# A change to a kernel

A Trainium2 kernel in raw Bass. Each change is traced through the code before it is run; then its result is given, and at the end why.

## The inputs

From the reference program:

~~~python
kernel_name = 'mk_vit_tower_cls_d1_tok_img768_r4_720362'
~~~

The reference program's inputs, by name, type and shape:

~~~text
x: float32 [16, 3, 96, 96]
cls_tok: float32 [1, 1, 192]
L0_tok_W_emb: float32 [768, 192]
L0_tok_b_emb: float32 [192]
L0_tok_pos_embedding: float32 [1, 37, 192]
L0_tok_cls_token: float32 [1, 1, 192]
L0_attn_qkv_w: float32 [576, 192]
L0_attn_out_w: float32 [192, 192]
L0_attn_anchor_q: float32 [1, 12, 192]
L0_attn_w_local: float32 []
L0_attn_w_stride: float32 []
L0_attn_w_global: float32 []
L0_ffn_Wg: float32 [192, 8]
L0_ffn_W1: float32 [8, 192, 768]
L0_ffn_b1: float32 [8, 768]
L0_ffn_W2: float32 [8, 768, 192]
L0_ffn_b2: float32 [8, 192]
~~~

## The kernel

This version passes the check below. Parts that the changes do not touch are left out, as marked.

~~~python
from contextlib import ExitStack
import numpy as np
import concourse.bass as bass
from concourse import mybir
F32 = mybir.dt.float32
F32R = mybir.dt.float32r
I32 = mybir.dt.int32
U32 = mybir.dt.uint32
ALU = mybir.AluOpType
ACT = mybir.ActivationFunctionType
AX = mybir.AxisListType
IMAGES = 16
# ... lines 13 to 19 left out
GROUPS = -(-IMAGES // PER)
# ... lines 21 to 31 left out
E, DF = 8, 768
# ... lines 33 to 35 left out
REGION = -(-TOK // SLOTS)
EXTRA = (TOP * TOK - 1) // SLOTS
TILES = E + EXTRA
EMPTY = E * REGION
PASS = DF // 2
AHEAD = 4
WARM = 30
HEAD = 128
TAIL = D - HEAD
WIDE = D + TAIL
ROW = WIDE + 2
DIRECT = GROUPS - 3
REPEATS = ((0, 1, 2), (3, 4, 5), (6, 7))
# ... lines 49 to 54 stand in the diff
def group(g):
    n = min(PER, IMAGES - PER * g)
    return g * GTOK, n * SEQ, n
CONSTS = {
    "ident": (128, 128),
    "band": (GTOK + 1, GTOK),
    "blk": (HALF, HALF),
    "ablk": (HA, HALF),
    "parity": (HALF, 2),
    "pair": (HALF, TW),
    "vmask": (GTOK, 2 * PER),
    "strided": (GTOK, GTOK),
    "tri": (GTOK, E * E),
# ... lines 68 to 115 left out
def build(nc, x, cls_tok, w_emb, b_emb, pos_emb, cls0, qkv_w, out_w, anchor_q, w_loc, w_str, w_glo,
# ... lines 117 to 120 left out
    with ExitStack() as ctx:
# ... lines 122 to 127 left out
        psum = ctx.enter_context(nc.psum_tensor("ps", [128, 8, 512], F32))
        ps = [psum[:, i, :] for i in range(8)]
# ... lines 130 to 137 left out
        ones = sb("ones", [128, 256])
# ... lines 139 to 177 left out
        qktok = sb("qktok", [GTOK + 1, KS, 2 * D])
# ... lines 179 to 241 left out
        before = const("before")
# ... lines 243 to 252 left out
        w1_in = sem("w1_in")
# ... lines 254 to 291 left out
        dv = sem("dv")
# ... lines 293 to 301 left out
        dv_embedded = sem("dv_embedded")
        dv_moments = sem("dv_moments")
        dv_features = sem("dv_features")
# ... lines 305 to 308 left out
        dv_windows = sem("dv_windows")
        dv_h2 = sem("dv_h2")
        dv_top = sem("dv_top")
        dv_logits = sem("dv_logits")
        dv_places = sem("dv_places")
# ... lines 314 to 337 left out
        ac_exp = sem("ac_exp")
        ac_v = sem("ac_v")
        ac_keys_turned = sem("ac_keys_turned")
        ac_local_queries = sem("ac_local_queries")
        ac_strided_queries = sem("ac_strided_queries")
        ac_global_queries = sem("ac_global_queries")
        ac_from_anchors = sem("ac_from_anchors")
# ... lines 345 to 379 left out
        def halves_of(bank, n):
            return bank.rearrange("p (i t) -> p i t", i=2)[:, :, 0:n]
# ... lines 382 to 389 left out
        def attention_over(engine):
            engine.wait_ge(pe_heads, GROUPS)
        @block.sync
        def _(sp):
# ... lines 394 to 413 left out
            for e in range(0, E, 2):
                sp.dma_start(w1s[:, e:e + 2, 0], w1[e:e + 2, 0:HEAD].rearrange("e p f -> p e f")).then_inc(w1_in, 16)
                sp.dma_start(w1s[0:TAIL, e:e + 2, 1], w1[e:e + 2, HEAD:D].rearrange("e p f -> p e f")).then_inc(w1_in, 16)
# ... lines 417 to 431 left out
            attention_over(sp)
# ... lines 433 to 454 left out
            for g in range(GROUPS):
                t0, n, _ = group(g)
                sp.wait_ge(dv_first, g + 1)
                sp.dma_start(sums[t0:t0 + n, :], first[0:n, g, :]).then_inc(sums_in, 16)
            for e in REPEATS[2]:
                repeat_high(e)
            sp.wait_ge(dv_tab, 1)
            for j in range(NS, TILES):
                sp.wait_ge(pe_tile_turned, j - NS + 1)
                sp.wait_ge(added, 16 * (j - NS + 1))
                load_tile(j)
            sp.wait_ge(added, 16 * TILES)
            flat = out.rearrange("b s d -> (b s) d")
            sp.dma_start(flat.rearrange("(q r) c -> q (r c)", q=IMAGES),
                         sums[0:TOK].rearrange("(q r) c -> q (r c)", q=IMAGES)).then_inc(out_done, 16)
            sp.wait_ge(out_done, 16)
        @block.tensor
        def _(pe):
# ... lines 473 to 478 stand in the diff
            def turn_patches(k):
                for wh in range(2):
                    u = 2 * k + wh
                    if wh:
                        pe.wait_ge(ac_patch_rows, k // 2 + 1)
                    else:
                        pe.wait_ge(dv_patch_rows, k // 2 + 1)
                    if u >= 4:
                        pe.wait_ge(ac_patches if wh else dv_patches, k - 1)
                    for w in range(3):
                        last = pe.transpose(ps[u % 4][:, w * ROWS:(w + 1) * ROWS],
                                            xr[:, 3 * wh + w, 8 * k:8 * k + 8, :].rearrange("p y x -> p (y x)"),
                                            ident[0:ROWS, 0:ROWS])
                    last.then_inc(pe_patch_turned, 1)
            def embed_part(g, k):
                t0, n, _ = group(g)
                ins = pe.matmul(ps[6 + g % 2][0:n, 0:D], xT[:, k, t0:t0 + n], wemb[:, k, :],
# ... lines 496 to 506 left out
            for k in range(KCH):
                turn_patches(k)
                if k == 1:
                    hold_clock(ps[4], 10)
                if k >= 2:
                    first_parts(k - 2)
                if k == 3:
                    hold_clock(ps[4], 4)
# ... lines 515 to 531 left out
            def turn_anchors():
# ... lines 533 to 541 left out
                for i in range(2):
                    anchors = aqT[:, i].rearrange("p h d -> p (h d)")
                    pe.transpose(ps[5][0:HALF, i * HA:(i + 1) * HA], anchors, ident[0:HA, 0:HA])
                    last = pe.matmul(ps[5][0:GTOK, 160 + i * HALF:160 + (i + 1) * HALF], ones[0:HA, 0:GTOK], anchors,
                                     start=True, stop=True)
                last.then_inc(pe_weights_turned, 1)
            def embed(g):
                pe.wait_ge(dv_embedded, g - 1)
                for k in range(KCH):
                    embed_part(g, k)
            def xhat_turn(g):
                t0, n, _ = group(g)
                pe.wait_ge(ac_xhat, g + 1)
                if g >= 4:
                    pe.wait_ge(dv_embedded, GROUPS)
# ... lines 557 to 564 left out
            hold_clock(ps[1], 2)
            xhat_turn(0)
            hold_clock(ps[1], 2)
            def project_qkv(g):
                t0, n, _ = group(g)
# ... lines 570 to 575 left out
                elif g == 1:
                    pe.wait_ge(dv_features, 1)
                if g >= 1:
                    pe.wait_ge(ac_keys_turned, g)
                for i in range(2):
                    k = HALF + 1 - i
                    last = pe.matmul(ps[2][0:n, 0:2 * D], xhT[0:k, i, t0:t0 + n], wT[0:k, i, 0:2 * D],
                                     start=(i == 0), stop=(i == 1))
                last.then_inc(pe_qk, 1)
                for i in range(2):
                    last = pe.matmul(ps[3][0:n, 0:D], xhT[0:HALF, i, t0:t0 + n], wT[0:HALF, i, 2 * D:3 * D],
                                     start=(i == 0), stop=(i == 1))
                last.then_inc(pe_v, 1)
# ... lines 589 to 595 stand in the diff
            def outputs(g, i):
                t0, n, imgs = group(g)
                w = n
                pe.wait_ge(dv_keys_values, g + 1)
                pe.wait_ge(dv_windows, 2 * g + 2)
                pe.wait_ge(gp_head_values, 2 * (g + 1))
                pe.wait_ge(ac_from_anchors, g + 1)
                if g >= 1:
                    pe.wait_ge(ac_heads, g)
                else:
                    pe.wait_ge(ac_xhat_turned, GROUPS)
                for a in range(2):
                    for r in range(PAIRS):
                        hh = i * HH + 2 * r + a
                        pe.matmul(ps[7][TW * r:TW * (r + 1), i * GTOK:i * GTOK + w], vexp[0:n, g % 2, hh, :],
                                  at[0:n, g % 2, hh, 0:w], start=(a == 0), stop=False, skip_group_check=True)
                for kind in range(2):
                    for b in range(imgs):
                        cols = slice(b * SEQ, (b + 1) * SEQ)
                        for r in range(PAIRS):
                            rows = slice(TW * r, TW * (r + 1))
                            last = pe.matmul(ps[7][rows, i * GTOK + b * SEQ:i * GTOK + (b + 1) * SEQ],
                                             kvb[rows, g % 2, i, kind * PER + b, :], qx[rows, g % 2, kind, i, cols],
                                             start=False, stop=(kind == 1 and b == imgs - 1), skip_group_check=True)
                if i == 1:
                    last.then_inc(pe_heads, 1)
            def key_sums(g):
                t0, n, _ = group(g)
                pe.wait_ge(dv_features, g + 1)
                if g >= 1:
                    pe.wait_ge(dv_key_sums, g)
                else:
# ... lines 628 to 633 stand in the diff
                t0, n, imgs = group(g)
                pe.wait_ge(ac_v, g + 1)
                for i in range(2):
                    keys = ktok[0:n, g % KS, i * HALF:(i + 1) * HALF]
                    c = i * (GTOK + PER)
                    pe.transpose(ps[3][0:HALF, c:c + n], keys, ident[0:n, 0:n])
                    last = pe.matmul(ps[3][0:HALF, c + n:c + n + imgs], keys, vmask[0:n, PER:PER + imgs], start=True, stop=True)
                last.then_inc(pe_keys_turned, 1)
            def turn_queries(g):
                t0, n, imgs = group(g)
                pe.wait_ge(dv_queries, g + 1)
                pe.wait_ge(dv_features, min(g + 2, GROUPS))
                for kind in range(2):
                    for i in range(2):
                        c = (2 * kind + i) * GTOK
                        last = pe.transpose(ps[2][0:HALF, c:c + n], qsc[0:n, g % 2, kind, i * HALF:(i + 1) * HALF],
                                            ident[0:n, 0:n])
# ... lines 651 to 658 stand in the diff
                last.then_inc(pe_queries_turned, 1)
            def through_anchors(g):
                t0, n, imgs = group(g)
                pe.wait_ge(ac_global_queries, g + 1)
                pe.wait_ge(ac_keys_turned, g + 1)
                if g == 0:
# ... lines 665 to 672 stand in the diff
                for i in range(2):
                    last = pe.matmul(ps[0][0:HA, 256 + i * PER:256 + i * PER + imgs], aq[:, i, :], kT[:, g % 3, i, n:n + imgs],
                                     start=True, stop=True)
                last.then_inc(pe_on_anchors, 1)
            def keys_values(g):
                n = group(g)[1]
                pe.wait_ge(gp_masked_values, 2 * (g + 1))
                if g >= 1:
                    pe.wait_ge(dv_windows, 2 * g)
                for i in range(2):
                    for r in range(PAIRS):
                        c = i * HALF + r * TW
                        last = pe.matmul(ps[5][TW * r:TW * (r + 1), i * KV:(i + 1) * KV], ktok[0:n, g % KS, c:c + TW],
                                         vm[0:n, g % 2, i, r].rearrange("p k c -> p (k c)"), start=True, stop=True)
                last.then_inc(pe_keys_values, 1)
            def scores(g, i):
                t0, n, _ = group(g)
                if i == 0:
                    pe.wait_ge(ac_keys_turned, g + 1)
# ... lines 692 to 699 stand in the diff
                    pe.wait_ge(dv_windows, 2 * g + 1)
                for r in range(PAIRS):
                    rows = slice(TW * r, TW * (r + 1))
                    last = pe.matmul(psum[0:n, 4 + r, 0:2 * n], kT[rows, g % 3, i, 0:n], qlb[rows, g % 2, i, :, 0:n],
                                     start=True, stop=True)
                last.then_inc(pe_scores, 1)
            def from_anchors(g):
                t0, n, _ = group(g)
                pe.wait_ge(dv_anchored, g + 1)
                for i in range(2):
                    last = pe.matmul(ps[0][0:HALF, i * GTOK:i * GTOK + n], aqT[:, i].rearrange("p h d -> p (h d)"),
                                     qas[:, g % 2, i, 0:n], start=True, stop=True)
                last.then_inc(pe_from_anchors, 1)
# ... lines 713 to 719 stand in the diff
                    last = pe.transpose(ps[1][0:HALF, i * GTOK:i * GTOK + n],
                                        row[0:n, g, 0, i * HALF:(i + 1) * HALF], ident[0:n, 0:n])
                last.then_inc(pe_x2_turned, 1)
            def logits(g):
                t0, n, _ = group(g)
                pe.wait_ge(ac_x2_turned, g + 1)
                for i in range(2):
                    last = pe.matmul(ps[1][0:n, 256:256 + E], x2T[:, g % 2, i, 0:n], wgs[:, i, :],
                                     start=(i == 0), stop=(i == 1))
                last.then_inc(pe_logits, 1)
# ... lines 730 to 736 stand in the diff
                pe.matmul(ps[4][0:n, 0:E], ones[0:GTOK, 0:n], run[:, g, :], start=False, stop=True).then_inc(pe_places, 1)
            def turn_combine(gs):
                pe.wait_ge(dv_combine, gs[-1] + 1)
                if gs[0] == 0:
                    pe.wait_ge(dv_windows, 2 * GROUPS)
                else:
                    pe.wait_ge(ac_combine_turned, 1)
                for g in gs:
                    n = group(g)[1]
                    last = pe.transpose(ps[5][0:E, (g - gs[0]) * GTOK:(g - gs[0]) * GTOK + n], comb[0:n, g, :], ident[0:n, 0:n])
                last.then_inc(pe_combine_turned, 1)
            def output_biases(gs):
                pe.wait_ge(ac_combine_turned, 1 if gs[0] == 0 else 2)
                if gs[0] == 0:
                    pe.wait_ge(dv_windows, 2 * GROUPS)
                    pe.wait_ge(ac_heads, GROUPS)
                else:
                    pe.wait_ge(dv_places, GROUPS)
                for g in gs:
# ... lines 756 to 836 stand in the diff
                    pe.wait_ge(dv_x_low, j - 1)
                pe.transpose(ps[j % 2][:, 0:SLOTS], xs[:, j % NS, 0:HEAD], ident)
                pe.transpose(ps[j % 2][:, SLOTS:2 * SLOTS],
                             xs[:, j % NS, HEAD:WIDE],
                             ident).then_inc(pe_tile_turned, 1)
            def of_expert(weights, expert):
                return weights[:, bass.ds(expert, 1)].rearrange("p e f -> p (e f)")
            def hidden(j, expert):
                pe.wait_ge(ac_x_high, j + 1)
                pe.wait_ge(dv_x_low, j + 1)
                for c in range(2):
                    if j >= 1:
# ... lines 849 to 912 left out
        def _(ve):
            links = [0]
            def link(ins):
                links[0] += 1
                ins.then_inc(dv, 1)
                ve.wait_ge(dv, links[0])
            ve.memset(ones[:], 1.0).then_inc(dv_one, 1)
# ... lines 920 to 958 left out
            def embedded(g):
                n = group(g)[1]
                ve.wait_ge(pe_embedded, g + 1)
                ve.tensor_tensor(h[0:n, g, :], ps[6 + g % 2][0:n, 0:D], hbase[0:n, :], ALU.add).then_inc(dv_embedded, 1)
                ve.wait_ge(dv_embedded, g + 1)
                moments(g, n, h[0:n, g, :])
            embedded(0)
            embedded(1)
            blend_from_largest()
            def features(g):
                t0, n, _ = group(g)
                src = ps[2][0:n, 0:2 * D]
                ve.wait_ge(pe_qk, g + 1)
                ve.wait_ge(ac_exp, g + 1)
# ... lines 973 to 986 stand in the diff
                link(ve.reciprocal(den[0:n], den[0:n]))
                if g >= 2:
                    ve.wait_ge(pe_queries_turned, 2 * (g - 1))
                ve.tensor_tensor(qsc[0:n, g % 2].rearrange("p a (h d) -> p a h d", d=HD),
                                 qtok[0:n, g % KS, :].rearrange("p (h d) -> p h d", d=HD).unsqueeze(1).broadcast_to([n, 3, HEADS, HD]),
                                 den[0:n].unsqueeze(3).broadcast_to([n, 3, HEADS, HD]), ALU.mult).then_inc(dv_queries, 1)
            def over_anchors(g):
                t0, n, imgs = group(g)
                r = reca[:, g % 2, :, 0:imgs]
                ve.wait_ge(pe_on_anchors, g + 1)
                link(ve.tensor_scalar(r, ps[0][0:HA, 256:256 + 2 * PER].rearrange("p (i b) -> p i b", i=2)[:, :, 0:imgs],
                                      EPS_DEN, None, ALU.max))
# ... lines 999 to 1012 left out
            def windows(g, i):
                t0, n, _ = group(g)
                ve.wait_ge(pe_scores, 2 * g + i + 1)
                ve.tensor_tensor(at[0:n, g % 2, HH * i:HH * (i + 1), 0:n].rearrange("p (r a) s -> p r a s", a=2),
                                 psum[0:n, 4:7, 0:2 * n].rearrange("p r (a s) -> p r a s", a=2),
                                 bandw[0:n, 0:n].unsqueeze(1).unsqueeze(1).broadcast_to([n, PAIRS, 2, n]),
                                 ALU.mult).then_inc(dv_windows, 1)
            def residual(g):
                t0, n, _ = group(g)
                ve.wait_ge(pe_projected, g + 1)
                ve.tensor_tensor(h[0:n, g, :], ps[0][0:n, 0:D], h[0:n, g, :], ALU.add).then_inc(dv_h2, 1)
                ve.wait_ge(dv_h2, g + 1)
                moments(g, n, h[0:n, g, :])
            def take_logits(g):
                n = group(g)[1]
                ve.wait_ge(pe_logits, g + 1)
                ve.tensor_copy(logit[0:n, g, :], ps[1][0:n, 256:256 + E]).then_inc(dv_logits, 1)
                ve.wait_ge(dv_logits, g + 1)
            def take_places(g):
                n = group(g)[1]
                ve.wait_ge(pe_places, g + 1)
                ve.tensor_copy(slot[0:n, g, :], ps[4][0:n, 0:E]).then_inc(dv_places, 1)
                ve.wait_ge(dv_places, g + 1)
            def route(g, found):
# ... lines 1037 to 1040 left out
                if g >= DIRECT:
                    search.then_inc(dv_logits, 1)
                    ve.wait_ge(dv_logits, g + 1)
# ... lines 1044 to 1051 left out
            def route_kept(g):
                route(g, logit[0:group(g)[1], g, :])
            def route_direct(g):
                ve.wait_ge(pe_logits, g + 1)
                route(g, ps[1][0:group(g)[1], 256:256 + E])
            def shares(g):
                n = group(g)[1]
                ve.wait_ge(ac_weight_exp, g + 1)
                link(ve.tensor_scalar(share[0:n, g, 1:2], share[0:n, g, 0:1], 1.0, None, ALU.add))
                link(ve.reciprocal(row[0:n, g, 0, WIDE:WIDE + 1], share[0:n, g, 1:2]))
                ve.wait_ge(gp_row, g + 1)
                link(ve.tensor_tensor(row[0:n, g, 1, WIDE:WIDE + 1], row[0:n, g, 0, WIDE:WIDE + 1], share[0:n, g, 0:1], ALU.mult))
            def send(g, placed):
                n = group(g)[1]
                choose = ve.tensor_tensor(pick[0:n], sel[0:n, g], placed.unsqueeze(1).broadcast_to([n, TOP, E]), ALU.mult)
                if g >= DIRECT:
                    choose.then_inc(dv_places, 1)
                    ve.wait_ge(dv_places, g + 1)
# ... lines 1070 to 1072 left out
                    ve.tensor_reduce(index[0:n, g, :], pick[0:n], AX.X, ALU.add).then_inc(dv_row, 1)
            def send_kept(g):
                send(g, slot[0:group(g)[1], g, :])
            def send_direct(g):
                ve.wait_ge(pe_places, g + 1)
                send(g, ps[4][0:group(g)[1], 0:E])
            def combine(g):
                n = group(g)[1]
                link(ve.tensor_scalar(part[0:n], sel[0:n, g, 0, :], row[0:n, g, 0, WIDE:WIDE + 1], None, ALU.mult))
                ve.scalar_tensor_tensor(comb[0:n, g, :], sel[0:n, g, 1, :], row[0:n, g, 1, WIDE:WIDE + 1], part[0:n],
                                        ALU.mult, ALU.add).then_inc(dv_combine, 1)
                ve.wait_ge(dv_combine, g + 1)
            ve.wait_ge(gp_route_zero, 3)
# ... lines 1086 to 1092 stand in the diff
                    blend_masks()
# ... lines 1094 to 1143 stand in the diff
            send_direct(GROUPS - 1)
            combine(GROUPS - 1)
            attention_over(ve)
            link(ve.tensor_scalar(xend[TAIL:BIAS_LO], ones[TAIL:BIAS_LO, 0:2].unsqueeze(2).broadcast_to([BIAS_LO - TAIL, 2, SLOTS]),
                                  0.0, None, ALU.mult))
            for r in (TAIL, BIAS_LO):
                link(ve.tensor_copy(xend[r:r + 1], ones[r:r + 1, 0:2].unsqueeze(2).broadcast_to([1, 2, SLOTS])))
            def weights_low(e):
                ve.wait_ge(ac_w1_high, e + 1)
                ve.tensor_tensor(w1lo[:, e, 0], w1s[:, e, 0], w1hi[:, e, 0].bitcast(F32), ALU.subtract)
                ve.tensor_tensor(w1lo[0:TAIL, e, 1], w1s[0:TAIL, e, 1], w1hi[0:TAIL, e, 1].bitcast(F32),
                                 ALU.subtract).then_inc(dv_w1_low, 1)
            ve.wait_ge(pe_counts, 1)
# ... lines 1157 to 1160 left out
            count, start, end, rest = (tiles[:, k, :] for k in range(4))
            link(ve.tensor_tensor(full[:], counts[:].unsqueeze(2).broadcast_to([1, E, REGION - 1]),
                                  const("full").rearrange("p (e r) -> p e r", e=E), ALU.is_gt))
            link(ve.tensor_reduce(count, full[:], AX.X, ALU.add))
            link(ve.tensor_tensor(ge[:, 0, 0:E, :], count.unsqueeze(1).broadcast_to([1, E, E]),
                                  tri[0:1].rearrange("p (a b) -> p a b", a=E), ALU.mult))
            link(ve.tensor_reduce(start, ge[:, 0, 0:E, :], AX.X, ALU.add))
            link(ve.tensor_tensor(end, start, count, ALU.add))
            link(ve.tensor_scalar(rest, count, -1.0, float(REGION), ALU.mult, ALU.add))
# ... lines 1170 to 1186 left out
            for g in range(GROUPS):
                t0, n, _ = group(g)
# ... lines 1189 to 1205 left out
        def _(ac):
# ... lines 1207 to 1226 left out
            def root(g, layer):
                t0, n, _ = group(g)
                u = GROUPS * layer + g + 1
                ac.wait_ge(dv_moments, u)
                ac.activation(rstd[0:n, g:g + 1], mv[0:n, g, 1:2], ACT.Ln, bias=epsv[0:n, 0:1]).then_inc(ac_log, 1)
                ac.activation(shift[0:n, g, 0:1], mv[0:n, g, 0:1], ACT.Copy, scale=-1.0).then_inc(ac_mean, 1)
                ac.wait_ge(ac_log, u)
                ac.activation(rstd[0:n, g:g + 1], rstd[0:n, g:g + 1], ACT.Exp, scale=-0.5).then_inc(ac_root, 1)
                ac.wait_ge(ac_root, u)
                ac.wait_ge(ac_mean, u)
                ac.activation(shift[0:n, g, 1:2], shift[0:n, g, 0:1], ACT.Copy, scale=rstd[0:n, g:g + 1]).then_inc(ac_shift, 1)
                ac.wait_ge(ac_shift, u)
                dst, done = (xn[0:n, g, :], ac_xhat) if layer == 0 else (row[0:n, g, 0, 0:D], ac_x2)
                ac.activation(dst, h[0:n, g, :], ACT.Identity, scale=rstd[0:n, g:g + 1], bias=shift[0:n, g, 1:2]).then_inc(done, 1)
            def xhat_out(g):
                t0, n, _ = group(g)
                ac.wait_ge(pe_xhat_turned, g + 1)
                ac.activation(xhT[0:HALF, :, t0:t0 + n],
# ... lines 1245 to 1252 left out
            root(0, 0)
# ... lines 1254 to 1256 left out
            root(1, 0)
# ... lines 1258 to 1265 left out
            def heads_out(g):
                t0, n, _ = group(g)
                ac.wait_ge(pe_heads, g + 1)
                if g >= 2:
                    ac.wait_ge(pe_projected, g - 1)
                ac.activation(oT[:, g % 2, :, 0:n],
                              ps[7][0:HALF, 0:2 * GTOK].rearrange("p (i t) -> p i t", i=2)[:, :, 0:n], ACT.Copy).then_inc(ac_heads, 1)
            def spread(g):
                t0, n, imgs = group(g)
# ... lines 1275 to 1287 left out
                ac.activation(qgT[:, g % 2, :, 0:n],
                              ps[1][0:HALF, 0:2 * GTOK].rearrange("p (i t) -> p i t", i=2)[:, :, 0:n], ACT.Copy).then_inc(ac_global_queries, 1)
            def weight(g):
                t0, n, _ = group(g)
                ac.wait_ge(dv_top, g + 1)
                ac.activation(share[0:n, g, 0:1], top[0:n, g, 0:1], ACT.Exp, bias=top[0:n, g, 1:2],
                              scale=-1.0).then_inc(ac_weight_exp, 1)
            def x2_out(g):
                t0, n, _ = group(g)
                ac.wait_ge(pe_x2_turned, g + 1)
                if g >= 2:
                    ac.wait_ge(pe_logits, g - 1)
                ac.activation(x2T[:, g % 2, :, 0:n],
                              ps[1][0:HALF, 0:2 * GTOK].rearrange("p (i t) -> p i t", i=2)[:, :, 0:n],
                              ACT.Copy).then_inc(ac_x2_turned, 1)
            patches_over(ac)
            def combine_out(c):
                lo, hi = 4 * c * GTOK, (4 * GTOK, TOK)[c]
                ac.wait_ge(pe_combine_turned, c + 1)
                ac.activation(cT[:, lo:hi], ps[5][0:E, 0:hi - lo], ACT.Copy).then_inc(ac_combine_turned, 1)
# ... lines 1308 to 1314 stand in the diff
                    if t - 1 >= 3:
                        ac.wait_ge(pe_scores, 2 * (t - 3))
                    ac.activation(kT[:, (t - 1) % 3, :, 0:n + imgs],
# ... lines 1318 to 1343 stand in the diff
                    ac.wait_ge(pe_from_anchors, g + 1)
# ... lines 1345 to 1352 stand in the diff
                    if t >= 1:
                        ac.wait_ge(dv_features, t)
                    ac.activation(qkexp[0:n, :], ps[2][0:n, 0:2 * D], ACT.Exp, bias=epsv[0:n, 1:2]).then_inc(ac_exp, 1)
                    ac.wait_ge(pe_v, t + 1)
# ... lines 1357 to 1362 stand in the diff
                    root(2, 0)
# ... lines 1364 to 1373 stand in the diff
                ac.wait_ge(pe_tile_turned, j + 1)
                if j >= 2:
                    ac.wait_ge(pe_hidden, 2 * (j - 1))
                ac.activation(xhi[:, j % 2], ps[j % 2][:, 0:2 * SLOTS].rearrange("p (i t) -> p i t", i=2), ACT.Copy)
                ac.activation(xend[0:TAIL, j % 2, :], ps[j % 2][0:TAIL, SLOTS:2 * SLOTS], ACT.Copy).then_inc(ac_x_high, 1)
            def weigh(j):
                ac.wait_ge(pe_answers, j + 1)
                if j >= 2:
                    ac.wait_ge(added, 16 * (j - 1))
                ac.activation(ys[:, j % 2, :], ps[6 + j % 2][:, 0:D], ACT.Copy,
                              scale=xs[:, j % NS, WIDE:WIDE + 1]).then_inc(ac_answers, 1)
            weights_high(5)
            combine_out(1)
            tokens_high(0)
            tokens_high(1)
            for j in range(TILES):
# ... lines 1390 to 1397 left out
                if j + 6 < E:
                    weights_high(j + 6)
# ... lines 1400 to 1405 left out
        def _(po):
# ... lines 1407 to 1446 left out
            for g in range(GROUPS):
                t0, n, imgs = group(g)
# ... lines 1449 to 1505 left out
~~~

## The check

Each version is built for the chip and then run in the instruction-level simulator with its race detector on. The run must end, and the outputs must be finite and agree with the reference within bounds. A version can fail by a data race, a semaphore race, a deadlock, NaN or inf, wrong values, a read of memory that it has not written, or a refusal by the build. The simulator fills memory that was never written with NaN and refuses most reads of bytes that still belong to an earlier tile.

## Change 1, to the kernel above

~~~diff
--- before.py
+++ after.py
@@ -49,6 +49,19 @@
 BIAS_LO = 96
 END = BIAS_LO + 1
 NS = 6
+FILL = (
+    (0, 0, 0, 0, 0, 0, 0),
+    (0, 0, 0, 0, 0, 0, 0),
+    (2, 0, 0, 0, 0, 0, 0),
+    (0, 3, 0, 1, 1, 0, 0),
+    (0, 1, 0, 1, 0, 0, 0),
+    (0, 1, 0, 1, 0, 0, 0),
+    (0, 1, 0, 1, 1, 1, 1),
+    (1, 2, 1, 1, 1, 1, 1),
+    (2, 2, 1, 1, 1, 1, 1),
+    (1, 0, 1, 2, 2, 1, 1),
+)
+TAIL_FILL = (3, 1, 5, 14)
 EPS_LN = 1e-5
 EPS_DEN = 1e-6
 ROWS = IMAGES * GRID
@@ -473,6 +486,9 @@
             def hold_clock(bank, count):
                 for _ in range(count):
                     pe.matmul(bank[:, 0:128], ones[:, 0:128], ones[:, 0:128], start=True, stop=True)
+            def hold_aside(count, bank=ps[7]):
+                for _ in range(count):
+                    pe.matmul(bank[96:128, 0:256], ones[:, 0:32], ones[:], start=True, stop=True)
             pe.wait_ge(dv_one, 1)
             hold_clock(ps[4], WARM)
             pe.wait_ge(ident_in, 16)
@@ -589,7 +605,7 @@
             def project_out(g):
                 t0, n, _ = group(g)
                 pe.wait_ge(ac_heads, g + 1)
-                pe.wait_ge(ac_from_anchors, min(g + 2, GROUPS))
+                pe.wait_ge(ac_from_anchors, g + 1)
                 for i in range(2):
                     last = pe.matmul(ps[0][0:n, 0:D], oT[:, g % 2, i, 0:n], woT[:, i, :], start=(i == 0), stop=(i == 1))
                 last.then_inc(pe_projected, 1)
@@ -628,6 +644,8 @@
                     pe.wait_ge(ac_weights, 6)
                 if g >= 3:
                     pe.wait_ge(dv_windows, 2 * (g - 2))
+                if g >= 5:
+                    pe.wait_ge(dv_places, g - 4)
                 pe.matmul(ps[4][0:n, 0:D], band[:, 0:n], ktok[:, g % KS, :], start=True, stop=True)
                 pe.matmul(ps[4][0:n, D:2 * D], strided[0:n, 0:n], ktok[0:n, g % KS, :], start=True, stop=True).then_inc(pe_key_sums, 1)
             def turn_keys(g):
@@ -651,8 +669,8 @@
                 last.then_inc(pe_queries_turned, 1)
                 if g == 0:
                     pe.wait_ge(ac_xhat_turned, 4)
-                if g >= 4:
-                    pe.wait_ge(dv_logits, g - 3)
+                if g >= 3:
+                    pe.wait_ge(dv_logits, g - 2)
                 for i in range(2):
                     last = pe.transpose(ps[1][0:HALF, i * GTOK:i * GTOK + n], qsc[0:n, g % 2, 2, i * HALF:(i + 1) * HALF],
                                         ident[0:n, 0:n])
@@ -665,8 +683,8 @@
                     pe.wait_ge(ac_xhat_turned, 3)
                 if g >= 1:
                     pe.wait_ge(ac_from_anchors, g)
-                if g >= 2:
-                    pe.wait_ge(dv_h2, g - 1)
+                if g >= 1:
+                    pe.wait_ge(dv_h2, g)
                 for i in range(2):
                     pe.matmul(ps[0][0:HA, i * GTOK:i * GTOK + n], aq[:, i, :], qgT[:, g % 2, i, 0:n],
                               start=True, stop=True)
@@ -692,8 +710,8 @@
                     pe.wait_ge(ac_local_queries, g + 1)
                     pe.wait_ge(dv_keys_values, g + 1)
                     pe.wait_ge(dv_key_sums, min(g + 3, GROUPS))
-                    if g >= 4:
-                        pe.wait_ge(dv_places, g - 3)
+                    if g >= 3:
+                        pe.wait_ge(dv_places, g - 2)
                     if g == 0:
                         pe.wait_ge(dv_embedded, GROUPS)
                 else:
@@ -713,7 +731,7 @@
             def x2_turn(g):
                 t0, n, _ = group(g)
                 pe.wait_ge(ac_x2, g + 1)
-                pe.wait_ge(ac_global_queries, min(g + 4, GROUPS))
+                pe.wait_ge(ac_global_queries, min(g + 3, GROUPS))
                 if g >= 1:
                     pe.wait_ge(dv_logits, g)
                 for i in range(2):
@@ -730,7 +748,7 @@
             def places(g):
                 t0, n, _ = group(g)
                 pe.wait_ge(dv_both, 2 * g + 1)
-                pe.wait_ge(dv_windows, 2 * min(g + 4, GROUPS))
+                pe.wait_ge(dv_windows, 2 * min(g + 3, GROUPS))
                 if g >= 1:
                     pe.wait_ge(dv_places, g)
                 pe.matmul(ps[4][0:n, 0:E], before[0:n, 0:n], both[0:n, g, :], start=True, stop=False)
@@ -756,81 +774,69 @@
                     t0, n, _ = group(g)
                     pe.matmul(ps[(6, 7, 4)[g // 2]][0:n, (g % 2) * 256:(g % 2) * 256 + D], cT[:, t0:t0 + n], b2s[:],
                               start=True, stop=True).then_inc(pe_out_bias, 1)
-            for t in range(GROUPS + 5):
-                if t == 3:
+            for t in range(GROUPS + 4):
+                if t == 2:
+                    pe.wait_ge(dv_embedded, 4)
+                if t == 4:
                     pe.wait_ge(wg_in, 32)
-                if 0 <= t - 3 < GROUPS:
-                    through_anchors(t - 3)
-                    keys_values(t - 3)
-                if t == 2:
-                    hold_clock(ps[5], 4)
                 if 0 <= t - 1 < GROUPS:
                     key_sums(t - 1)
                     turn_keys(t - 1)
+                hold_aside(FILL[t][0])
+                if 0 <= t - 3 < GROUPS:
+                    keys_values(t - 3)
                 if 1 <= t < 4:
                     xhat_turn(t + 1)
-                if t == GROUPS + 2:
-                    pe.wait_ge(ac_keys_turned, GROUPS)
-                    hold_clock(ps[3], 4)
-                if t == GROUPS + 3:
-                    hold_clock(ps[3], 3)
                 if 0 <= t - 4 < GROUPS:
-                    outputs(t - 4, 0)
-                if t == GROUPS + 3:
-                    hold_clock(ps[3], 1)
-                    x2_turn(GROUPS - 2)
-                    hold_clock(ps[3], 3)
-                    places(GROUPS - 3)
+                    project_out(t - 4)
+                if 0 <= t - 3 < GROUPS:
+                    through_anchors(t - 3)
+                hold_aside(FILL[t][1])
                 if 0 <= t - 3 < GROUPS:
                     scores(t - 3, 0)
                 if 0 <= t - 2 < GROUPS:
                     turn_queries(t - 2)
                 if t == 3:
                     xhat_turn(5)
-                if 0 <= t - 4 < GROUPS:
-                    outputs(t - 4, 1)
-                if t == GROUPS + 4:
-                    hold_clock(ps[3], 8)
+                hold_aside(FILL[t][2])
                 if 0 <= t - 3 < GROUPS:
                     from_anchors(t - 3)
-                if t - 5 == GROUPS - 1 or 0 <= t - 5 < GROUPS - 2:
-                    x2_turn(t - 5)
-                if t == GROUPS + 2:
-                    hold_clock(ps[3], 4)
+                hold_aside(FILL[t][3])
                 if 0 <= t - 3 < GROUPS:
                     scores(t - 3, 1)
-                if t >= GROUPS + 3:
-                    hold_clock(ps[3], 1)
-                if 0 <= t - 5 < GROUPS:
-                    logits(t - 5)
-                if t == GROUPS + 3:
-                    hold_clock(ps[3], 1)
-                if 0 <= t - 6 < GROUPS - 3:
-                    places(t - 6)
+                hold_aside(FILL[t][4])
                 if 0 <= t - 4 < GROUPS:
-                    project_out(t - 4)
-                if t == GROUPS + 3:
-                    hold_clock(ps[3], 2)
-                    places(GROUPS - 2)
-                    turn_combine(range(4))
+                    x2_turn(t - 4)
                 if 1 <= t < GROUPS - 3:
                     embed(t + 3)
                 if t < GROUPS:
                     project_qkv(t)
+                hold_aside(FILL[t][5])
+                if 0 <= t - 4 < GROUPS:
+                    logits(t - 4)
+                if 0 <= t - 3 < GROUPS:
+                    outputs(t - 3, 0)
+                    outputs(t - 3, 1)
+                if 0 <= t - 5 < GROUPS - 1:
+                    places(t - 5)
+                hold_aside(FILL[t][6])
+                if t == GROUPS + 3:
+                    turn_combine(range(4))
                 if t == 0:
                     turn_anchors()
                     xhat_turn(1)
                     embed(2)
                     embed(3)
-            hold_clock(ps[3], 6)
+            hold_aside(TAIL_FILL[0])
             places(GROUPS - 1)
             pe.wait_ge(dv_both, 2 * GROUPS)
             pe.matmul(ps[0][0:1, 0:E], ones[0:GTOK, 0:1], run[:, GROUPS, :], start=True, stop=True).then_inc(pe_counts, 1)
             output_biases(range(4))
+            hold_aside(TAIL_FILL[1], ps[3])
             turn_combine(range(4, GROUPS))
-            hold_clock(ps[3], 3)
+            hold_aside(TAIL_FILL[2], ps[3])
             output_biases(range(4, GROUPS))
-            hold_clock(ps[3], 6)
+            hold_aside(TAIL_FILL[3], ps[3])
             def turn_tokens(j):
                 pe.wait_ge(xs_in[j % NS], 16 * (j // NS + 1))
                 if j >= 2:
@@ -973,14 +979,18 @@
                 if g >= KS:
                     ve.wait_ge(pe_keys_values, g - KS + 1)
                 ve.scalar_tensor_tensor(qktok[0:n, g % KS, :], src, 1.0, qkexp[0:n, :], ALU.max, ALU.min).then_inc(dv_features, 1)
-            def scaled_queries(g):
+            query_links = {}
+            def query_products(g):
                 t0, n, _ = group(g)
                 ve.tensor_tensor(prod[0:n, 2, :], qtok[0:n, g % KS, :], aqs[0:n, :], ALU.mult).then_inc(dv, 1)
                 links[0] += 1
+                query_links[g] = links[0]
                 ve.wait_ge(pe_key_sums, g + 1)
                 ve.tensor_tensor(prod[0:n, 0:2, :], ps[4][0:n, 0:2 * D].rearrange("p (a c) -> p a c", a=2),
                                  qtok[0:n, g % KS, :].unsqueeze(1).broadcast_to([n, 2, D]), ALU.mult).then_inc(dv_key_sums, 1)
-                ve.wait_ge(dv, links[0])
+            def scaled_queries(g):
+                n = group(g)[1]
+                ve.wait_ge(dv, query_links[g])
                 ve.wait_ge(dv_key_sums, g + 1)
                 link(ve.tensor_reduce(den[0:n], prod[0:n].rearrange("p a (h d) -> p a h d", d=HD), AX.X, ALU.add))
                 link(ve.tensor_scalar(den[0:n], den[0:n], EPS_DEN, None, ALU.max))
@@ -1086,7 +1096,7 @@
             ve.wait_ge(consts_in, 16)
             ve.wait_ge(gp_ktok_one, 1)
             patches_over(ve)
-            for t in range(GROUPS + 5):
+            for t in range(GROUPS + 4):
                 if t == 1:
                     ve.wait_ge(ac_anchor_sum, 1)
                 if t == 2:
@@ -1094,50 +1104,50 @@
                 if t == 3:
                     turning_over(ve)
                     embedding_over(ve)
+                if 0 <= t - 1 < GROUPS:
+                    query_products(t - 1)
                 if 0 <= t - 3 < GROUPS:
                     own_blocks(t - 3)
+                if 0 <= t - 4 < GROUPS:
+                    residual(t - 4)
+                if 0 <= t - 3 < GROUPS:
                     over_anchors(t - 3)
+                if 0 <= t - 3 < GROUPS:
+                    windows(t - 3, 0)
+                    windows(t - 3, 1)
+                if 0 <= t - 5 < DIRECT:
+                    route_kept(t - 5)
                 if 0 <= t - 1 < GROUPS:
                     scaled_queries(t - 1)
-                if 0 <= t - 3 < GROUPS:
-                    windows(t - 3, 0)
-                if 0 <= t - 6 < DIRECT:
-                    route_kept(t - 6)
-                if 0 <= t - 3 < GROUPS:
-                    windows(t - 3, 1)
-                if 0 <= t - 7 < DIRECT - 1:
-                    shares(t - 7)
-                    send_kept(t - 7)
-                    combine(t - 7)
-                if t == GROUPS + 3:
+                if 0 <= t - 6 < DIRECT - 1:
+                    shares(t - 6)
+                    send_kept(t - 6)
+                    combine(t - 6)
+                if t < GROUPS:
+                    features(t)
+                if 0 <= t - 4 < DIRECT:
+                    take_logits(t - 4)
+                if 0 <= t - 5 < DIRECT:
+                    take_places(t - 5)
+                if t == GROUPS + 1:
+                    route_direct(GROUPS - 3)
+                    shares(DIRECT - 1)
+                    send_kept(DIRECT - 1)
+                    combine(DIRECT - 1)
+                if t == GROUPS + 2:
                     shares(GROUPS - 3)
                     send_direct(GROUPS - 3)
                     combine(GROUPS - 3)
                     route_direct(GROUPS - 2)
+                if t == GROUPS + 3:
                     shares(GROUPS - 2)
-                if 0 <= t - 4 < GROUPS:
-                    residual(t - 4)
-                if 0 <= t - 5 < DIRECT:
-                    take_logits(t - 5)
-                if t == GROUPS + 2:
-                    route_direct(GROUPS - 3)
-                if t == GROUPS + 3:
                     send_direct(GROUPS - 2)
                     combine(GROUPS - 2)
-                if 0 <= t - 6 < DIRECT:
-                    take_places(t - 6)
-                if t == GROUPS + 2:
-                    shares(DIRECT - 1)
-                    send_kept(DIRECT - 1)
-                    combine(DIRECT - 1)
-                if t < GROUPS:
-                    features(t)
                 if 1 <= t < GROUPS - 3:
                     embedded(t + 3)
                 if t == 0:
                     blend()
                     embedded(2)
-                if t == 0:
                     embedded(3)
             route_direct(GROUPS - 1)
             shares(GROUPS - 1)
@@ -1308,7 +1318,7 @@
             def weights_high(e):
                 ac.activation(w1hi[:, e, 0], w1s[:, e, 0], ACT.Copy)
                 ac.activation(w1hi[0:TAIL, e, 1], w1s[0:TAIL, e, 1], ACT.Copy).then_inc(ac_w1_high, 1)
-            for t in range(GROUPS + 5):
+            for t in range(GROUPS + 4):
                 if 0 <= t - 1 < GROUPS:
                     t0, n, imgs = group(t - 1)
                     ac.wait_ge(pe_keys_turned, t)
@@ -1318,26 +1328,16 @@
                                   ps[3][0:HALF, 0:2 * (GTOK + PER)].rearrange("p (i t) -> p i t", i=2)[:, :, 0:n + imgs], ACT.Copy).then_inc(ac_keys_turned, 1)
                 if 1 <= t < 4:
                     xhat_out(t + 1)
+                if t == GROUPS + 2:
+                    weight(GROUPS - 3)
+                if t == GROUPS + 3:
+                    weight(GROUPS - 2)
+                if 0 <= t - 4 < GROUPS:
+                    root(t - 4, 1)
                 if 0 <= t - 2 < GROUPS:
                     spread(t - 2)
                 if t == 3:
                     xhat_out(5)
-                if t == GROUPS + 3:
-                    weight(GROUPS - 3)
-                    x2_out(GROUPS - 2)
-                if 0 <= t - 4 < GROUPS:
-                    heads_out(t - 4)
-                if t == GROUPS + 3:
-                    attention_over(ac)
-                    ac.wait_ge(w1_in, 16 * E)
-                    weights_high(0)
-                    weight(GROUPS - 2)
-                    root(GROUPS - 1, 1)
-                    combine_out(0)
-                    x2_out(GROUPS - 1)
-                    weight(GROUPS - 1)
-                if 0 <= t - 5 < GROUPS - 2:
-                    x2_out(t - 5)
                 if 0 <= t - 3 < GROUPS:
                     g = t - 3
                     t0, n, imgs = group(g)
@@ -1345,8 +1345,10 @@
                     if g >= 2:
                         ac.wait_ge(pe_heads, g - 1)
                     ac.activation(qx[:, g % 2, 1, :, 0:n], halves_of(ps[0][0:HALF, 0:2 * GTOK], n), ACT.Copy).then_inc(ac_from_anchors, 1)
-                if 0 <= t - 6 < GROUPS - 3:
-                    weight(t - 6)
+                if 0 <= t - 4 < GROUPS:
+                    x2_out(t - 4)
+                if 0 <= t - 5 < GROUPS - 3:
+                    weight(t - 5)
                 if t < GROUPS:
                     t0, n, _ = group(t)
                     ac.wait_ge(pe_qk, t + 1)
@@ -1357,6 +1359,8 @@
                     if t >= 3:
                         ac.wait_ge(gp_head_values, 2 * (t - 2))
                     ac.activation(vtok[0:n, t % 3, :], ps[3][0:n, 0:D], ACT.Copy).then_inc(ac_v, 1)
+                if 0 <= t - 3 < GROUPS:
+                    heads_out(t - 3)
                 if t == 0:
                     anchors_out()
                     xhat_out(1)
@@ -1364,10 +1368,15 @@
                     turning_over(ac)
                 if t + 3 < GROUPS:
                     root(t + 3, 0)
-                if 0 <= t - 4 < GROUPS - 1:
-                    root(t - 4, 1)
-                if t >= GROUPS + 3:
-                    weights_high(t - GROUPS - 2)
+                if t == GROUPS + 2:
+                    attention_over(ac)
+                    ac.wait_ge(w1_in, 16 * E)
+                    weights_high(0)
+                if t == GROUPS + 3:
+                    combine_out(0)
+                    weight(GROUPS - 1)
+                    weights_high(1)
+                    weights_high(2)
             weights_high(3)
             weights_high(4)
             def tokens_high(j):
~~~

### Trace

1. Hunks in order.
- Constants: new `FILL` (ten rows of seven) and `TAIL_FILL`.
- PE: new `hold_aside`, which writes partitions 96-127, columns 0-255 of bank 7 (or bank 3).
- Wait thresholds: `project_out`, `key_sums`, `turn_queries`, `through_anchors`, `scores`, `x2_turn` and `places` are retuned on `ac_from_anchors`, `dv_places`, `dv_logits`, `dv_h2`, `ac_global_queries` and `dv_windows`.
- PE loop: `GROUPS + 4` trips. `outputs` moves to t-3, `x2_turn` and `logits` to t-4, `places` to t-5; `project_out` moves to the front of the step.
- DVE: `scaled_queries` is split in two, and the loop is reordered.
- ACT: `heads_out` moves to t-3, `x2_out` and `root(.,1)` run early at t-4, `weight` at t-5, and `attention_over` at t=8.

2. Sizes. `xhat_turn(5)` stands alone, `embed(t+3)` runs for `1 <= t < GROUPS-3`, and `(6, 7, 4)[g // 2]` covers three pairs; so GROUPS = 6, PER = 3 and DIRECT = 3. The last group holds one image. Trips are t = 0..9, and `FILL` has rows 0..9. No index runs out.

3. Is `hold_aside` legal? `ones[:, 0:32]` is 128x32, `ones[:]` is [128, 256], and the output is 32 partitions by 256 fp32, half a bank. A start at partition 96 is one of the four column tile positions in the Trainium skill's TensorE page. `ones` was written before `dv_one`, which PE awaits.

4. Does it spoil bank 7? `outputs` writes rows `TW*r` for r = 0..2, and `heads_out` reads `ps[7][0:HALF]`. Three pairs of width TW fill HALF; transposes with two halves of D, and inputs of width 192, point to D = 192, HALF = 96. The filler is then quadrant 3 and the others quadrants 0-2. The Trainium skill's PSUM page says `first_mm` clears bits per bank and quadrant, and that accesses to different quadrants of a bank do not collide. So an ACT read of 0-95 beside the filler is clean.

5. Rows above 95 of bank 7 are used by `embed` for odd g, with n possibly above 96. Groups 1 and 3 are full. The first filler is `FILL[2][0] = 2` at t=2, behind `pe.wait_ge(dv_embedded, 4)`, which is `embedded(3)`'s read. Group 5 has a third of the rows, far below 96. `output_biases` writes bank 7 later on the same PE, and the following fillers use `ps[3]`. In bank 3, `turn_keys(5)` waits `ac_v` 6, so the last read of high rows is over. Closed.

6. Bank 0. At step t the PE order is `project_out(t-4)`, `through_anchors(t-3)`, `from_anchors(t-3)`. `project_out(0)` at t=4 follows `from_anchors(0)` at t=3, and `ac_from_anchors >= 1` covers its reader. `through_anchors(1)` waits `dv_h2 >= 1`, which is `residual(0)`; DVE runs it before `over_anchors(1)`, so no circle. At t=9 `project_out(5)` needs `ac_heads` 6, from `heads_out(5)` at t=8. Good.

7. Bank 1. At step t: `turn_queries(t-2)`, `x2_turn(t-4)`, `logits(t-4)`. `turn_queries(3)` at t=5 waits `dv_logits >= 1`, from `take_logits(0)` at t=4; `turn_queries(5)` at t=7 waits 3, taken at t=6. `x2_turn(0)` at t=4 waits `ac_global_queries >= 3`, from `spread(2)` at t=4. ACT reaches that after `root(0,1)`, fed by `residual(0)`, whose matmul is early on PE. `x2_turn(4)` at t=8 waits `dv_logits` 4, from `route_direct(3)` at t=7; `x2_turn(5)` at t=9 waits 5, from `route_direct(4)` at t=8. Each `dv_logits` wait closes one step back.

8. Bank 4. From t = 1 its PE users in the loop are `key_sums(t-1)`, `scores(t-3)` and `places(t-5)`. `places(0)` at t=5 waits `dv_windows` 6, which is `windows(2,1)` at t=5. `key_sums(5)` at t=6 waits `dv_places` 1, taken at t=5. `scores(3)` at t=6 also waits 1, and `scores(5)` at t=8 waits 3, from `take_places(2)` at t=7. Before `scores`, `dv_key_sums >= min(g+3, 6)` is met by `query_products(t-1)`, first on DVE in the step. The bank is ordered throughout.

9. Does splitting the queries break `prod` or the counter? `query_products` raises `dv` and records `query_links[g]`. Later `link` calls raise it further on the same in-order engine, and the wait is `>=`. `prod` is rewritten at the next step, after the earlier `tensor_reduce` was waited for by `link`. The new waits in between have their suppliers: `windows(t-3,1)` needs `scores(.,1)`, before which PE needs `dv_queries` only from the previous step. No cycle.

10. Rotated buffers. `at[g%2]` is rewritten by `windows(g)` after `pe_scores`, and PE runs `outputs(g-2)` at t=g+1, ahead of `scores(g)` at g+3; matmuls complete in program order. `oT`: `heads_out(g)` at g+3 waits `pe_projected >= g-1`, issued at g+2. `qx`: ACT waits `pe_heads >= g-1`, from t=g+1. `kT`: `pe_scores >= 2(t-3)` also covers `through_anchors`, still earlier than `scores` in the step.

11. Tail. At t=8 DVE runs `shares(3)` (ACT `weight(3)` at t=8, `dv_top` 4 from t=7), then `send_direct(3)`, which needs `places(3)` at the end of PE's step 8. That follows `outputs(5)`, fed by `from_anchors(5)`. At t=9 `weight(4)` needs `dv_top` 5 from t=8, and `send_direct(4)` needs `places(4)`, after `logits(5)`, which depends on `residual(5)`; DVE runs that first. `turn_combine(range(4))` needs `dv_combine` 4, from t=8. ACT then runs `combine_out(0)` and `weight(5)`, and `route_direct(5)` feeds the latter. It ends.

12. `attention_over(ac)` still waits `pe_heads` 6 before `weights_high(0)`. `outputs(5)` follows all reads of `vexp`, `at`, `kvb` and `qx`. The memory layout and the Pool loop are left out, so nothing rests on them. `wg_in` is awaited at t=4, before `logits(0)` at t=4. ACT `root` counts remain in order: layer 0 ends at t=2, layer 1 starts at t=4.

13. Weighing. No printed line shows a circle or an uncovered reuse. The riskiest new access is the filler in bank 7 beside `heads_out` and the embedding reads. The quadrant split at partition 96 closes the first, and `pe.wait_ge(dv_embedded, 4)` the second. The residual risk is a bank conflict judged more coarsely than by quadrant, or an ordering in omitted lines. The forecast is a pass.

Verdict before the run: it passes the check (chance of passing: 77 in 100).

### Result

The version failed with a data race.

~~~text
RaceCondition: Single-core race (core 0)
READ(qktok) without proper synchronization with prior op WRITE(qktok) which is DVE instruction #72, but this READ is only synchronized with DVE instructions through #70.
Prior Instruction I-3467 : DVE TensorScalarPtr wait:S[ac_exp]>=4 out=[dt.float32@qktok_set+1152:[[1536, 114], [1, 384]]] in=[dt.float32@ps_set+1024:[[4096, 114], [1, 384]], 1, dt.float32@qkexp_set:[[384, 114], [1, 384]]] op0=AluOpType.max reverse0=False op1=AluOpType.min reverse1=False apply_transpose=False is_tensor_scalar_addr=False is_scalar_tensor_tensor=True is_tensor_tensor_scan=False negate_second_output=False  update:S[dv_features]++1
Current Instruction I-3468 : DVE TensorTensor out=[dt.float32@prod_set+384:[[576, 114], [1, 192]]] in=[dt.float32@qktok_set+1152:[[1536, 114], [1, 192]], dt.float32@aqs_set:[[192, 114], [1, 192]]] op=AluOpType.mult  update:S[dv]++1
~~~

## Trying a fix

The message pairs DVE write #72, the `features(3)` write of `qktok` behind `ac_exp>=4`, with the first product of `query_products(3)`. That read is only synchronized with DVE through #70. In the DVE loop `features(3)` comes late in step 3, and at t=3 neither `take_logits` nor `embedded` follows it. The change puts `query_products(t - 1)` first in step 4, so no wait lies between write and read. Before, `own_blocks` and the linked `over_anchors` came first. The fault comes from that move. Engine order does not make written data visible; the Trainium skill's VectorE page asks for a semaphore. A repair must wait for `dv_features >= g + 1` before the first product. Inside `query_products` it covers every group and the second product too. `scaled_queries` reads `qtok` later, so it is covered as well.

~~~diff
--- before.py
+++ after.py
@@ -983,4 +983,5 @@
             def query_products(g):
                 t0, n, _ = group(g)
+                ve.wait_ge(dv_features, g + 1)
                 ve.tensor_tensor(prod[0:n, 2, :], qtok[0:n, g % KS, :], aqs[0:n, :], ALU.mult).then_inc(dv, 1)
                 links[0] += 1
~~~

`dv_features` rises once per group on the write itself, so `g + 1` counts exactly the needed write. `features(g)` was issued one step earlier, so the wait cannot close a circle. No buffer or count changes. The risk is a second fault hidden so far: same-engine uses in the reordered steps from t=4 on, or an order in the left-out Pool loop. The printed waits on banks 0, 1, 4 and 7 recount cleanly. Chance of passing: 80 in 100.

The patched version passed the check.

The run confirms that `ve.wait_ge(dv_features, g + 1)` removes the reported race and that the second fault feared in the forecast does not appear in the check; the patched version was not run on a chip. The patch cures the fault. It waits for the write's own increment and leaves the moved loops, the split queries and the fillers as the change has them. The repair need not wait on `dv_features` itself, as the text before the run has it: a wait on a DVE compute instruction issued after that write, placed before the product, would order the read too.

## Why change 1 failed

The deciding rule is that a DVE read needs a wait that covers the DVE write it depends on, such as one on that write or on a later DVE compute instruction, or an explicit drain, even though both stand in one in-order queue. The message applies it, and the Trainium skill's VectorE page agrees that DRAIN does not make a same-engine read-after-write safe.

Before the change the `link` in `over_anchors(1)` waited on such a later instruction.

The page's measured stale cases are a `[P,1]` scalar and a writer's tail. Here columns 0-191 of a 384-column write are read, so harm on a chip is unsettled.

The trace in hindsight. Step 9 went wrong. It asked "Does splitting the queries break `prod` or the counter?" and followed only `prod`, `dv` and the suppliers of waits. It never took the other operand, `qtok[0:n, g % KS, :]`, back to its writer `features(g)`, so it took for granted that the moved read was still ordered after that write.

Listing the DVE instructions from `features(t)` to `query_products(t)` in the next step would have shown the gap. At t = 0 to 2 `embedded` waits in between, and at t = 4 and 5 `take_logits` does. Only t = 3 has nothing.

Step 13's "No printed line shows a circle or an uncovered reuse" overlooks the same read. Its riskiest access, the filler in bank 7, was not the fault, and the patched version passed with it in place.

To carry over. When a DVE read is moved, find the last DVE write of each operand and name the wait or explicit drain between them that covers it, such as a wait on that write or on a later DVE compute instruction, for every trip, including the trips where conditional neighbours are absent. A wait inside a neighbour that used to come first may have been the only ordering.
